# A change to a kernel

A Trainium2 kernel in raw Bass. Each change is traced through the code before it is run; then its result is given, and at the end why.

## The inputs

From the reference program:

~~~python
kernel_name = 'mk_perceiver_d2_seqx_r4_9c1bb4'
~~~

The reference program's inputs, by name, type and shape:

~~~text
x: float32 [1, 256, 512]
ctx_2048: float32 [1, 4096, 512]
mask_BxS2_bk0: bool [1, 4096]
L0_attn_wq: float32 [512, 512]
L0_attn_wk: float32 [512, 512]
L0_attn_wv: float32 [512, 512]
L0_attn_wo: float32 [512, 512]
L0_ffn_gate_w: float32 [32, 512]
L0_ffn_w11: float32 [32, 256, 512]
L0_ffn_w33: float32 [32, 256, 512]
L0_ffn_w22: float32 [32, 512, 256]
L0_ffn_sw1: float32 [512, 512]
L0_ffn_sw2: float32 [512, 512]
L0_ffn_sw3: float32 [512, 512]
L1_attn_Wq: float32 [2048, 512]
L1_attn_bq: float32 [2048]
L1_attn_Wk: float32 [512, 512]
L1_attn_bk: float32 [512]
L1_attn_Wv: float32 [512, 512]
L1_attn_bv: float32 [512]
L1_attn_Wo: float32 [512, 2048]
L1_attn_bo: float32 [512]
L1_attn_key_weights: float32 [32]
L1_ffn_gate_w: float32 [512, 8]
L1_ffn_w_gate: float32 [8, 512, 352]
L1_ffn_w_up: float32 [8, 512, 352]
L1_ffn_w_down: float32 [8, 352, 512]
L1_ffn_sw_gate: float32 [512, 704]
L1_ffn_sw_up: float32 [512, 704]
L1_ffn_sw_down: float32 [704, 512]
~~~

## The kernel

This version passes the check below. Parts that the changes do not touch are left out, as marked.

~~~python
from contextlib import ExitStack
import concourse.bass as bass
from concourse import mybir
F32 = mybir.dt.float32
BF16 = mybir.dt.bfloat16
F32R = mybir.dt.float32r
ALU = mybir.AluOpType
ACT = mybir.ActivationFunctionType
AX = mybir.AxisListType
P = 128
T = 256
TA = T // P
D = 512
DC = D // P
S2 = 4096
# ... lines 16 to 21 stand in the diff
XT = XS // P
XHA = P // XC
XSCALE = 0.25
KR = 3 * XC + 2
XK = XS // 2
# ... lines 27 to 33 left out
LAGP = 7
PVLAG = 2
TURN_UNIT = 4
TURN_AT = 2 * (XP + TURN_UNIT - LAGP)
S_BANKS = [4, 5, 7]
class Count:
    def __init__(self, sem):
        self.sem, self.n = sem, 0
    def inc(self, ins, by=1):
# ... lines 43 to 47 left out
class Area:
    def __init__(self, nc, lo, hi):
        self.nc, self.base, self.hi = nc, lo, hi
    def at(self, kib, name, shape, dt=F32):
        n = size(dt)
        for d in shape[1:]:
            n *= d
        assert self.base + kib * 1024 + n <= self.hi, (name, kib, n)
        self.end = kib + n / 1024
        return self.nc.alloc_sbuf_tensor_at(name, shape, dt, offset=self.base + int(kib * 1024))
# ... lines 58 to 66 left out
    def sem(name):
        return ctx.enter_context(nc.semaphore(name))
    g.sem = sem
    g.bank = ctx.enter_context(nc.psum_tensor("bank", [P, 8, 512], F32))
    g.ident = sb("ident", [P, P])
    g.identb = sb("identb", [P, P], BF16)
# ... lines 73 to 87 left out
    g.area = Area(nc, base, base + g.arena_size)
# ... lines 89 to 97 left out
def norm_dve(g, dve, k, link):
    nc = g.nc
    for a in range(TA):
        ins = nc.vector.bn_stats(g.stats[:, a, :], g.X[:, a, :])
    link(ins)
    for a in range(TA):
        ins = nc.vector.bn_aggr(g.mv[:, a, :], g.stats[:, a, :])
# ... lines 105 to 113 left out
    for a in range(TA):
        nc.vector.tensor_scalar(g.xn[:, a, :], g.X[:, a, :], g.mv[:, a, 0:1], g.rstd[:, a, :],
                                ALU.subtract, ALU.mult).then_inc(g.xn_ready, 1)
# ... lines 117 to 121 left out
def norm_turn_act(g, act, k):
    for a in range(TA):
        act.wait_ge(g.xn_turned, TA * (k - 1) + a + 1)
        g.nc.scalar.copy(g.xnT[:, :, a * P:a * P + P],
                         g.bank[:, 6 + a, :].rearrange("p (d t) -> p d t", d=DC)).then_inc(g.xnT_ready, 1)
# ... lines 127 to 132 left out
def cross_attention_0(g, x, ctx_rows, ctx_vt, first_loads):
    nc, sem, bank, ident, X, xn = g.nc, g.sem, g.bank, g.ident, g.X, g.xn
    dve_step = g.dve_step
    at = g.area.at
    kst = at(32, "kst", [P, 2, XK], F32R)
    qst = at(64, "qst", [P, XH, D], F32R)
# ... lines 139 to 148 left out
    identr = at(172.5, "identr", [P, P], F32R)
# ... lines 150 to 166 left out
    negmax_turned = sem("negmax_turned")
    negmax_stacked = sem("negmax_stacked")
# ... lines 169 to 181 left out
    with nc.Block() as block:
        @block.sync
        def _(sp):
# ... lines 185 to 191 left out
            def load_stack(h, half):
                if half == 0:
                    sp.wait_ge(split_stored, 16 * h + 16)
                if h >= 2:
                    sp.wait_ge(scores, XT * (h - 2) + XT // 2 * (half + 1))
                for row, part in K_ROWS:
                    keys = kscratch[h, part].rearrange("(c s) n -> c (s n)", c=XC)
                    for j in range(2):
                        lo = half * XK // 2
                        sp.dma_start(kst[64 * j + row:64 * j + row + XC, h % 2, lo:lo + XK // 2].bitcast(F32),
                                     keys[:, j * XK + lo:j * XK + lo + XK // 2]).then_inc([stack_lo, stack_hi][half][h % 2], 16)
            def load_q(h):
                for row, part in Q_ROWS:
                    for j in range(2):
                        sp.dma_start(qst[64 * j + row:64 * j + row + XC, h, :].bitcast(F32),
                                     qsplit[XC * (h % XHA):XC * (h % XHA) + XC, part, h // XHA, :].bitcast(F32)).then_inc(stack_lo[h % 2], 16)
# ... lines 208 to 237 left out
            sp.wait_ge(scores, XT * (XH - 1))
            sp.wait_ge(o_stored[0], 16 * XH // 2)
            sp.wait_ge(o_stored[1], 16 * (XH // 2 - 1))
            for h in range(XH - 1):
                load_nd(h)
            sp.wait_ge(o_copied, XH)
            sp.dma_start(oscratch[XH - 1], osb[:, 1, :]).then_inc(o_stored[1], 16)
            sp.wait_ge(o_stored[1], 16 * XH // 2)
            load_nd(XH - 1)
        @block.gpsimd
        def _(pool):
            for j in range(2):
                nc.gpsimd.memset(qst[64 * j + 32:64 * j + 34, 0, :].bitcast(F32), 0.0).then_inc(const_set, 1)
# ... lines 251 to 256 left out
            for j in range(2):
                nc.gpsimd.memset(kst[64 * j + 32:64 * j + 34, 0, 0:XK // 2].bitcast(F32), 1.0).then_inc(const_set, 1)
            pool.wait_ge(const_set, 4)
            def split(h):
# ... lines 261 to 265 left out
                nc.gpsimd.tensor_tensor(ksplit[:, 1, :], kraw[:, h % 2, :], ksplit[:, 0, :].bitcast(F32),
                                        ALU.subtract).then_inc(split_step, 1)
# ... lines 268 to 275 left out
            for j in range(2):
                nc.gpsimd.memset(kst[64 * j + 32:64 * j + 34, 0, XK // 2:XK].bitcast(F32), 1.0).then_inc(const_set, 1)
# ... lines 278 to 280 left out
            for j in range(2):
                nc.gpsimd.memset(kst[64 * j + 32:64 * j + 34, 1, :].bitcast(F32), 1.0).then_inc(const_set, 1)
            for j in range(2):
                nc.gpsimd.memset(qst[64 * j + 32:64 * j + 34, 1:XH, :].bitcast(F32), 0.0).then_inc(const_set, 1)
            pool.wait_ge(const_set, 10)
            nc.gpsimd.tensor_copy(identr[:, :], ident[:, :]).then_inc(g.ident_ready, 1)
            pool.wait_ge(g.ident_ready, 3)
            nc.gpsimd.tensor_copy(g.identb[:, :], ident[:, :]).then_inc(g.ident_ready, 1)
# ... lines 289 to 294 left out
            for h in range(XH):
# ... lines 296 to 301 left out
                nc.gpsimd.tensor_tensor(nsplit[:, :, 33:98:64], both, nsplit[:, :, 32:97:64].bitcast(F32),
                                        ALU.subtract).then_inc(nsplit_step, 1)
# ... lines 304 to 308 left out
        def _(dve):
            def link(ins):
                dve.wait_ge(dve_step.sem, dve_step.inc(ins))
            dve.wait_ge(x_loaded, 16)
            norm_dve(g, dve, 0, link)
            for a in range(TA):
                dve.wait_ge(g.xn_ready, a + 1)
                nc.vector.tensor_copy(qsplit[:, 0, a], xn[:, a, :]).then_inc(qsplit_ready, 1)
                dve.wait_ge(qsplit_ready, 2 * a + 1)
                nc.vector.tensor_tensor(qsplit[:, 1, a], xn[:, a, :], qsplit[:, 0, a].bitcast(F32), ALU.subtract).then_inc(qsplit_ready, 1)
            for h in range(XH):
                for r in range(XP):
                    dve.wait_ge(pre_scores, XP * h + r + 1)
                    nc.vector.tensor_reduce(pm[:, h % 2, r % 4, r // 4:r // 4 + 1], bank[:, 2 * (r % 2):2 * (r % 2) + 2, :],
                                            AX.XY, ALU.max).then_inc(pre_reduced, 1)
                dve.wait_ge(pre_reduced, XP * (h + 1))
                nc.vector.tensor_reduce(negmax[:, h % 2, :], pm[:, h % 2], AX.X, ALU.max, negate=True).then_inc(negmax_ready, 1)
            for a in range(TA):
                dve.wait_ge(nd_loaded[a], 16 * XHA)
                for q in range(1, 4):
                    link(nc.vector.tensor_tensor(nd[a][:, 0], nd[a][:, 0], nd[a][:, q], ALU.add))
                link(nc.vector.reciprocal(nd[a][:, 1, 1, :], nd[a][:, 0, 1, :]))
                link(nc.vector.tensor_tensor(nd[a][:, 0, 0, :], nd[a][:, 0, 0, :], nd[a][:, 1, 1, :], ALU.mult))
                nc.vector.tensor_tensor(X[:, a, :], X[:, a, :], nd[a][:, 0, 0, :], ALU.add).then_inc(x_final, 1)
            dve.wait_ge(x_final, TA)
        @block.scalar
        def _(act):
            def copy_o(h):
                act.wait_ge(pv_done, XG * (h + 1))
                if h >= 2:
                    act.wait_ge(o_stored[h % 2], h // 2 * 16)
                nc.scalar.copy(osb[:, h % 2, :], bank[:, 6, :]).then_inc(o_copied, 1)
            def stack_negmax(h):
                act.wait_ge(negmax_turned, h + 1)
                for j in range(2):
                    rows = slice(64 * j + 32, 64 * j + 34)
                    nc.scalar.copy(qst[rows, h, :], bank[rows, s_bank(h - 1, TURN_AT), :]).then_inc(negmax_stacked, 1)
            act.wait_ge(kraw_loaded[0], 16)
            nc.scalar.copy(ksplit[:, 0, :], kraw[:, 0, :]).then_inc(split_step, 1)
            norm_act(g, act, 0)
            for row, part in Q_ROWS:
                act.wait_ge(qsplit_ready, part + 1)
                for j in range(2):
                    nc.scalar.dma_start(qst[64 * j + row:64 * j + row + XC, 0, :].bitcast(F32),
                                        qsplit[0:XC, part, 0, :].bitcast(F32)).then_inc(stack_lo[0], 16)
            stack_negmax(0)
            for h in range(XH):
                for n in range(XT):
                    if n == TURN_AT and h < XH - 1:
                        stack_negmax(h + 1)
                    act.wait_ge(scores, XT * h + n + 1)
                    if n % 4 == 0 and not (h == 0 and n < PR):
                        act.wait_ge(pv_done, XG * h + n // 4 + 1 - PR // 4)
                    nc.scalar.activation(probs[:, (XT * h + n) % PR, :], bank[:, s_bank(h, place(n)), :], ACT.Exp,
                                         scale=XSCALE).then_inc(probs_ready, 1)
                    if n == 4 and h > 0:
                        copy_o(h - 1)
            copy_o(XH - 1)
        @block.tensor
        def _(pe):
# ... lines 369 to 391 left out
            def score(h, n):
# ... lines 393 to 399 left out
                nc.tensor.matmul(bank[:, s_bank(h, slot), :], kst[64 * j:64 * j + KR, h % 2, m * P:m * P + P],
                                 qst[64 * j:64 * j + KR, h, :], start=True, stop=True).then_inc(scores, 1)
            def pv(h, q, half):
                cols = slice(D // 2 * half, D // 2 * half + D // 2)
                if half == 0:
# ... lines 405 to 409 left out
                for e in range(4):
                    n = 4 * q + e
                    ins = nc.tensor.matmul(bank[32 * e:32 * e + 32, 6, cols], vext[:, h % 2, chunk(n), :], probs[:, (XT * h + n) % PR, cols],
                                           start=q == 0 and half == 0, stop=q == XG - 1 and half == 1)
                if half == 1:
                    ins.then_inc(pv_done, 1)
            def late_score(h, n):
                s = n - 2 * LAGP
                if 0 <= s < XT and h < XH:
# ... lines 419 to 421 left out
            def late_values(h, i):
                q, half = divmod(i - LAGP - 1 - PVLAG, 2)
                if 0 <= q and h < XH:
                    pv(h, q, half)
                elif q < 0 and h > 0:
                    pv(h - 1, XG + q, half)
# ... lines 428 to 434 stand in the diff
            pe.wait_ge(const_set, 12)
            pe.wait_ge(g.ident_ready, 3)
            for h in range(XH):
                for i in range(XP):
                    if i == TURN_UNIT:
                        turn(h)
                    for e in range(2):
# ... lines 442 to 458 stand in the diff
    jobs = [("k", 0, a) for a in range(TA)] + [("v", 0, a) for a in range(TA)]
    jobs += [("q", c, a) for c in range(NQ // 512) for a in range(TA)]
    at = lambda kib, what, shape: area_at(kib, f"{name}_{what}", shape)
# ... lines 462 to 466 left out
    qT = at(kib + 20, "qT", [P, q_tiles, T])
    kT = at(2 * kib + 20, "kT", [P, 4, T])
    soft = at(2 * kib + 24, "soft", [P, SR, 3 * P])
# ... lines 470 to 476 stand in the diff
    rden = g.rden
    proj_done = sem(name + "_proj_done")
    rot_step = Count(sem(name + "_rot_step"))
# ... lines 480 to 493 left out
    wo_hi = sem(name + "_wo_hi")
    wo_lo = sem(name + "_wo_lo")
    out_done = sem(name + "_out_done")
    rot_jobs = [j for j, (kind, c, a) in enumerate(jobs) if kind != "v"]
    v_jobs = [j for j, (kind, c, a) in enumerate(jobs) if kind == "v"]
    with nc.Block() as block:
        @block.sync
        def _(sp):
            first_loads(sp)
            if later_loads:
                sp.wait_ge(proj_done, len(jobs))
                later_loads(sp)
        @block.tensor
        def _(pe):
            norm_turn_pe(g, pe, k)
            pe.wait_ge(g.xnT_ready, TA * k)
            for s, n in loaded:
                pe.wait_ge(s, n)
            def project(j):
                kind, c, a = jobs[j]
                if j >= 4:
                    if jobs[j - 4][0] == "v":
# ... lines 516 to 518 left out
                for d in range(DC):
                    ins = nc.tensor.matmul(bank[:, j % 4, :], g.xnT[:, d, a * P:a * P + P],
                                           w[kind][:, d, 512 * c:512 * c + 512], start=d == 0, stop=d == DC - 1)
                ins.then_inc(proj_done, 1)
            def turn(r):
                kind, c, a = jobs[rot_jobs[r]]
                pe.wait_ge(rotated, r + 1)
                if r >= 2:
                    pe.wait_ge(turn_copied, r - 1)
                src = (ktok if kind == "k" else qtok)[:, a, 512 * c:512 * c + 512]
# ... lines 529 to 534 stand in the diff
                while r < len(rot_jobs) and rot_jobs[r] <= j - 2:
                    turn(r)
# ... lines 537 to 543 stand in the diff
                    pe.wait_ge(maxed, 2 * n - 2)
                b, r0, q, kt = bank[:, n % 2, :], dk * (n % per), n // per, kv_tile_of(n)
                nc.tensor.matmul(b[:, 0:P], qT[r0:r0 + dk, q, 0:P], kT[r0:r0 + dk, kt, 0:P], start=True, stop=True)
                nc.tensor.matmul(b[:, P:3 * P], qT[r0:r0 + dk, q, P:T], kT[r0:r0 + dk, kt, :],
                                 start=True, stop=True).then_inc(s_ready, 1)
            def turn_probs(n):
# ... lines 550 to 552 left out
                for f in range(3):
                    ins = nc.tensor.transpose(bank[:, 2 + n % 2, f * P:f * P + P], soft[:, n % SR, f * P:f * P + P], g.ident[:, :])
                ins.then_inc(p_turned, 1)
            def values(n):
                pe.wait_ge(pt_copied, n + 1)
                q, r0, v0 = n // per, dk * (n % per), v_col_of(n)
                if n % per == 0 and q >= 2:
                    pe.wait_ge(ao_lo, q - 1)
                b = bank[r0:r0 + dk, 4 + q % 2, :]
# ... lines 562 to 571 stand in the diff
                    keep_busy()
                if 0 <= n - SR + 1 < heads:
                    turn_probs(n - SR + 1)
# ... lines 575 to 581 stand in the diff
                        pe.wait_ge(ao_lo, q_tiles if q else q_tiles - 1)
                    cols = slice(a * P, a * P + P)
                    for n, (l, r) in enumerate(((aohi, wo_high), (aolo, wo_high), (aohi, wo_rest))):
                        ins = nc.tensor.matmul(bank[:, 6 + a, :], l[:, q, cols], r[:, q, :],
                                               start=q == 0 and n == 0, stop=q == q_tiles - 1 and n == 2)
                ins.then_inc(out_done, 1)
        @block.vector
        def _(dve):
# ... lines 590 to 592 left out
            def rotate(r):
                kind, c, a = jobs[rot_jobs[r]]
                j = rot_jobs[r]
                dve.wait_ge(proj_done, j + 1)
# ... lines 597 to 602 left out
                cos = tab[:, a, 0, :].unsqueeze(1).to_broadcast([P, 512 // dk, dk])
# ... lines 604 to 625 left out
            for r in range(len(rot_jobs)):
                rotate(r)
                if r == 1:
                    for a in range(TA):
                        j = v_jobs[a]
                        dve.wait_ge(proj_done, j + 1)
# ... lines 632 to 635 left out
            def mask_max(n):
                dve.wait_ge(s_ready, n + 1)
                if n >= SR:
                    dve.wait_ge(p_turned, n - SR + 1)
                if n >= 2:
                    dve.wait_ge(exp_done, 2 * n - 2)
                for a, cols in enumerate((slice(0, P), slice(P, 3 * P))):
                    nc.vector.tensor_tensor_reduce(soft[:, n % SR, cols], bank[:, n % 2, cols], g.causal[:, cols], -1.0, HIGHEST,
                                                   ALU.add, ALU.min, nmax[:, n % 2, a:a + 1]).then_inc(maxed, 1)
            def invert(n):
# ... lines 646 to 648 left out
                nc.vector.tensor_scalar(soft[:, n % SR, 0:P], soft[:, n % SR, 0:P], rden[:, n % 2, 0:1], None, ALU.mult)
                nc.vector.tensor_scalar(soft[:, n % SR, P:3 * P], soft[:, n % SR, P:3 * P], rden[:, n % 2, 1:2], None,
                                        ALU.mult).then_inc(normed, 1)
            def rest_ao(q):
# ... lines 653 to 658 stand in the diff
                if 0 <= n - 1 < heads:
# ... lines 660 to 682 stand in the diff
            norm_turn_act(g, act, k)
            for r in range(len(rot_jobs)):
                kind, c, a = jobs[rot_jobs[r]]
                act.wait_ge(turned, r + 1)
                dst = kT if kind == "k" else qT
                nc.scalar.copy(dst[:, 4 * c:4 * c + 4, a * P:a * P + P],
                               bank[:, 4 + r % 2, :].rearrange("p (f t) -> p f t", f=4)).then_inc(turn_copied, 1)
            def exps(n):
                act.wait_ge(maxed, 2 * n + 2)
                if n >= 2:
                    act.wait_ge(inverted, n - 1)
                for a, cols in enumerate((slice(0, P), slice(P, 3 * P))):
                    nc.scalar.activation(soft[:, n % SR, cols], soft[:, n % SR, cols], ACT.Exp, scale=-1.0, bias=nmax[:, n % 2, a:a + 1],
                                         accum_out=denom[:, n % 2, a:a + 1]).then_inc(exp_done, 1)
            def copy_turned(n):
                act.wait_ge(p_turned, n + 1)
                if n >= 2:
                    act.wait_ge(pv_done, n - 1)
                nc.scalar.copy(turned_sb[:, n % 2, :], bank[:, 2 + n % 2, 0:3 * P]).then_inc(pt_copied, 1)
# ... lines 702 to 724 stand in the diff
    ahi = at(parts_at + 6, "ahi", [P, 4, T], F32R)
    alo = at(parts_at + 10, "alo", [P, 4, T], F32R)
    xhi = at(parts_at + 14, "xhi", [P, DC, T], F32R)
    xlo = at(parts_at + 18, "xlo", [P, DC, T], F32R)
    gates = Gates()
    gates.z = at(parts_at + 22, "z", [P, TA, E])
    gates.s = at(parts_at + 22.25, "s", [P, TA, E])
    gates.c = at(parts_at + 22.5, "c", [P, TA, E])
    gates.t = at(parts_at + 22.75, "t", [P, TA, E])
    gates.r = at(parts_at + 23, "r", [P, TA, E])
    gates.g8 = at(parts_at + 23.25, "g8", [P, TA, 8])
    gates.m = at(parts_at + 23.375, "m", [P, TA, 8])
    gates.one = at(parts_at + 23.5, "one", [P, TA, 1])
    gates.gt = at(0, "gt", [P, TA, E])
    gates.eq = at(0.25, "eq", [P, TA, E])
    gates.pre = at(0.5, "pre", [P, TA, E])
    gates.m8 = at(0.75, "m8", [P, TA, 8])
    cT = at(parts_at + 23.625, "cT", [E, T])
    cscratch = nc.dram_tensor(name + "_cscratch", [E, T], F32, kind="Internal").ap()
# ... lines 744 to 747 left out
    c_turned = sem(name + "_c_turned")
    c_copied = sem(name + "_c_copied")
    c_stored = sem(name + "_c_stored")
    c_first = sem(name + "_c_first")
# ... lines 752 to 759 stand in the diff
    act_made = sem(name + "_act_made")
    act_hi = sem(name + "_act_hi")
    act_ready = sem(name + "_act_ready")
    down_done = sem(name + "_down_done")
    def over_units(eng, step):
        for n in range(2):
            for j in range(U):
                step(n, n, j)
        for n in range(2, 6):
            for j in range(U):
                step(n, n % 4, j)
        if E > 8:
            with eng.Fori(1, E // 4 - 1) as i:
                for s in range(2, 6):
                    for j in range(U):
                        step(i * 4 + s, s % 4, j)
        for n in range(N - 4, N):
            for j in range(U):
                step(n, n % 4, j)
    def place(s, j):
        return (U * s + j) % 4
    def later(n, s, j, d):
        q, jj = divmod(j + d, U)
        if isinstance(n, int) and n + q >= N:
            return None
        return n + q, (s + q) % 4, jj
    def cut_high(act, n, s, j):
        if j == 0:
            act.wait_ge(raw_loaded[s % 2], (n - s % 2) * 8 + 16)
        if not (isinstance(n, int) and n < R):
            act.wait_ge(down_done, (n - R) * U + (j + 1))
        nc.scalar.copy(hi[s % R][:, j, :], raw[s % 2][:, j, :]).then_inc(w_hi, 1)
    def cut_rest(dve, n, s, j):
        dve.wait_ge(w_hi, n * U + (j + 1))
        nc.vector.tensor_tensor(lo[s % R][:, j, :], raw[s % 2][:, j, :], hi[s % R][:, j, :].bitcast(F32),
                                ALU.subtract).then_inc(w_lo, 1)
    with nc.Block() as block:
# ... lines 797 to 804 left out
        def _(sp):
            first_loads(sp)
            for n in range(2, N):
                if n == 4:
                    spread_c(sp)
                sp.wait_ge(w_lo, U * (n - 1))
                sp.dma_start(raw[n % 2][:, :, :].rearrange("p u w -> p (u w)"), wall[n]).then_inc(raw_loaded[n % 2], 16)
            if later_loads:
                later_loads(sp)
        @block.tensor
        def _(pe):
# ... lines 816 to 825 left out
            def down(n, s, j, last=False):
# ... lines 827 to 830 left out
                for a in range(TA):
                    for p, (l, w) in enumerate(((ahi, hi[s % R]), (alo, hi[s % R]), (ahi, lo[s % R]))):
                        ins = nc.tensor.matmul(bank[:, 4 + a, :], l[0:r, b, a * P:a * P + P], w[0:r, j, dn:dn + D],
                                               start=isinstance(n, int) and n == 0 and j == 0 and p == 0, stop=last and p == 2,
                                               skip_group_check=True)
                ins.then_inc(down_done, 1)
            def step(n, s, j):
                b, u, r = place(s, j), n * U + j, rows[j]
                pe.wait_ge(w_lo, u + 1)
                if not (isinstance(n, int) and u < 4):
                    pe.wait_ge(act_made, u - 3)
                for m in range(2):
                    for d in range(DC):
                        c = (m * DC + d) * P
                        for p, (w, xs) in enumerate(((hi[s % R], xhi), (hi[s % R], xlo), (lo[s % R], xhi))):
                            ins = nc.tensor.matmul(bank[0:r, b, m * T:m * T + T], w[:, j, c:c + r], xs[:, d, :],
                                                   start=d == 0 and p == 0, stop=d == DC - 1 and p == 2)
                ins.then_inc(gu_ready, 1)
                if isinstance(n, int) and u == AHEAD - 2:
                    pe.wait_ge(c_ready, 1)
                    for a in range(TA):
                        ins = nc.tensor.transpose(bank[0:E, 7, a * P:a * P + P], gates.c[:, a, :], g.ident[:, :])
# ... lines 853 to 855 left out
                elif not (isinstance(n, int) and n == 0):
                    down(n - 1, (s - 1) % 4, U - 2 + j)
            over_units(pe, step)
            down(N - 1, (N - 1) % 4, U - 2)
# ... lines 860 to 871 stand in the diff
            else:
                act.wait_ge(z_ready, 1)
                nc.scalar.activation(gates.s[:, :, :], bank[:, 6, 0:TA * E].rearrange("p (a e) -> p a e", a=TA), ACT.Exp,
                                     scale=-1.0).then_inc(gate_exp, 1)
            def step(n, s, j):
                b, u, r = place(s, j), n * U + j, rows[j]
                act.wait_ge(gu_ready, u + 1)
                if not (isinstance(n, int) and u < 4):
                    act.wait_ge(act_made, u - 3)
                nc.scalar.activation(silu[0:r, b, :], bank[0:r, b, 0:T], ACT.Silu).then_inc(silu_ready, 1)
                act.wait_ge(act_made, u + 1)
                if not (isinstance(n, int) and u < 4):
                    act.wait_ge(down_done, u - 3)
                nc.scalar.copy(ahi[0:r, b, :], acts[0:r, b % 2, :]).then_inc(act_hi, 1)
                if later(n, s, j, AHEAD):
                    cut_high(act, *later(n, s, j, AHEAD))
            over_units(act, step)
        @block.vector
        def _(dve):
# ... lines 891 to 899 stand in the diff
                dve.wait_ge(z_ready, 1)
                if choose == "softmax":
                    link(nc.vector.tensor_copy(G.z[:, :, :], bank[:, 6, 0:TA * E].rearrange("p (a e) -> p a e", a=TA)))
                    link(nc.vector.tensor_reduce(G.one[:, :, :], G.z[:, :, :], AX.X, ALU.max))
                    nc.vector.tensor_tensor(G.t[:, :, :], G.z[:, :, :], G.one[:, :, :].to_broadcast([P, TA, E]),
                                            ALU.subtract).then_inc(gate_in, 1)
# ... lines 906 to 908 left out
                    link(nc.vector.tensor_tensor(G.s[:, :, :], G.s[:, :, :], G.one[:, :, :].to_broadcast([P, TA, E]), ALU.mult))
                else:
                    dve.wait_ge(gate_exp, 1)
                    link(nc.vector.tensor_copy(G.z[:, :, :], bank[:, 6, 0:TA * E].rearrange("p (a e) -> p a e", a=TA)))
                    link(nc.vector.tensor_scalar(G.s[:, :, :], G.s[:, :, :], 1.0, None, ALU.add))
                    link(nc.vector.reciprocal(G.s[:, :, :], G.s[:, :, :]))
                def keep_top(out, val, n, top):
# ... lines 916 to 918 left out
                    least = G.m8[:, :, top - 1:top].to_broadcast([P, TA, n])
# ... lines 920 to 924 left out
                    link(nc.vector.tensor_tensor(pre, pre, G.one[:, :, :].to_broadcast([P, TA, n]), ALU.add))
# ... lines 926 to 928 left out
                if choose == "softmax":
                    keep_top(G.r[:, :, :], G.z, E, 2)
                    nc.vector.tensor_tensor(G.c[:, :, :], G.s[:, :, :], G.r[:, :, :], ALU.mult).then_inc(c_ready, 1)
                else:
# ... lines 933 to 935 left out
                    link(nc.vector.tensor_scalar(G.g8[:, :, :], G.m[:, :, :], 1.0, 1e30, ALU.subtract, ALU.mult))
                    for op, row in ((ALU.mult, G.m), (ALU.add, G.g8)):
                        for a in range(TA):
                            link(nc.vector.tensor_tensor(z4[:, a], z4[:, a], row[:, a, :].unsqueeze(2).to_broadcast([P, 8, 4]), op))
                    keep_top(G.r[:, :, :], G.z, E, 6)
# ... lines 941 to 943 left out
                    link(nc.vector.tensor_tensor(G.c[:, :, :], G.c[:, :, :], G.one[:, :, :].to_broadcast([P, TA, E]), ALU.mult))
# ... lines 945 to 947 left out
            nc.vector.tensor_copy(cT[:, :], bank[0:E, 7, 0:T]).then_inc(c_copied, 1)
            def step(n, s, j):
                b, u, r = place(s, j), n * U + j, rows[j]
                shared = isinstance(n, int) and n < 2
                dve.wait_ge(silu_ready, u + 1)
                if not shared:
                    c = cb[0:r, bass.ds(n - 2, 1), :].rearrange("p e t -> p (e t)")
                    nc.vector.tensor_tensor(silu[0:r, b, :], silu[0:r, b, :], c, ALU.mult).then_inc(weighted, 1)
                    dve.wait_ge(weighted, u - (2 * U - 1))
# ... lines 957 to 963 stand in the diff
                    dve.wait_ge(down_done, u - 3)
                nc.vector.tensor_tensor(alo[0:r, b, :], acts[0:r, b % 2, :], ahi[0:r, b, :].bitcast(F32),
                                        ALU.subtract).then_inc(act_ready, 1)
                if isinstance(n, int) and n == 1 and j == U - 1:
                    dve.wait_ge(c_first, 16)
                if isinstance(n, int) and n == 5 and j == U - 1:
                    dve.wait_ge(c_spread, 16)
            over_units(dve, step)
            dve.wait_ge(down_done, U * N)
            for a in range(TA):
                link(nc.vector.tensor_tensor(X[:, a, :], X[:, a, :], bank[:, 4 + a, :], ALU.add))
def cross_attention_1(g, k, ctxT, ctxT_loaded, ctx_chunks, mask, first_loads, later_loads):
    nc, sem, bank, X = g.nc, g.sem, g.bank, g.X
    at = g.area.at
    M = S2
    MC = M // 512
    MI = M // T
    MP = 4
# ... lines 982 to 984 left out
    xhi = at(52, "x1_xhi", [P, DC, T], F32R)
    xlo = at(56, "x1_xlo", [P, DC, T], F32R)
# ... lines 987 to 1005 left out
    w_hi = sem("x1_w_hi")
    w_lo = sem("x1_w_lo")
# ... lines 1008 to 1017 left out
    with nc.Block() as block:
        @block.sync
        def _(sp):
            sp.dma_start(mask8[:, :], mask.partition_broadcast(P)).then_inc(mask_loaded, 16)
            first_loads(sp)
            for c in range(MC):
                if c in (4, 5):
                    sp.wait_ge(s_ready, TA * (c - 4) + TA)
                if c == 6:
                    sp.wait_ge(s_masked, TA * MC)
                sp.dma_start(nat[c][:, :, :], ctx_chunks[c]).then_inc(nat_loaded[c], 16)
            later_loads(sp)
        @block.tensor
        def _(pe):
            norm_turn_pe(g, pe, k)
            pe.wait_ge(x_lo, 1)
            for c in range(MC):
                pe.wait_ge(w_lo, c + 1)
# ... lines 1036 to 1053 left out
            def read(i):
                c = i // 2
                pe.wait_ge(p_lo, i + 1)
                if i % 2 == 0:
                    pe.wait_ge(w_lo, MC + c + 1)
                for t in range(2):
                    m = 2 * i + t
                    for a in range(TA):
                        cols = slice(a * P, a * P + P)
# ... lines 1063 to 1072 left out
        def _(dve):
            def link(ins):
                dve.wait_ge(g.dve_step.sem, g.dve_step.inc(ins))
            def cut_rest(c):
                x, rest, _ = chunk(c)
                dve.wait_ge(w_hi, c + 1)
                nc.vector.tensor_tensor(rest[:, :, :], x[:, :, :], whi[c % 2][:, :, :].bitcast(F32),
                                        ALU.subtract).then_inc(w_lo, 1)
# ... lines 1081 to 1083 left out
            nc.vector.tensor_tensor(xlo[:, :, :], g.xnT[:, :, :], xhi[:, :, :].bitcast(F32), ALU.subtract).then_inc(x_lo, 1)
# ... lines 1085 to 1101 left out
            for i in range(MI):
                dve.wait_ge(p_hi, i + 1)
                nc.vector.tensor_tensor(plo[:, i % 4].rearrange("p t n -> p (t n)"), bank[:, 4 + i % 2, :],
                                        phi[:, i % 4].rearrange("p t n -> p (t n)").bitcast(F32), ALU.subtract).then_inc(p_lo, 1)
# ... lines 1106 to 1117 left out
        def _(act):
            def cut_high(c):
                x, _, loaded = chunk(c)
                act.wait_ge(loaded, 16)
                if 2 <= c < MC + 2:
                    act.wait_ge(s_ready, TA * (c - 1))
                elif c >= MC + 2:
                    act.wait_ge(pv_done, 2 * (c - MC - 1))
                nc.scalar.copy(whi[c % 2][:, :, :], x[:, :, :]).then_inc(w_hi, 1)
            def exps(q):
                for a in range(TA):
                    cols = slice(q * M // MP, (q + 1) * M // MP)
                    nc.scalar.activation(pr[:, a, cols], pr[:, a, cols], ACT.Exp, scale=SC, bias=nmx[:, a:a + 1],
                                         accum_out=sums[:, a, q:q + 1]).then_inc(exp_done, 1)
            norm_act(g, act, k)
            cut_high(0)
            norm_turn_act(g, act, k)
            act.wait_ge(g.xnT_ready, TA * k)
            nc.scalar.copy(xhi[:, :, :], g.xnT[:, :, :]).then_inc(x_hi, 1)
            for c in range(1, MC + 1):
                cut_high(c)
            act.wait_ge(maxed, 1)
            exps(0)
            for i in range(MI):
                act.wait_ge(p_turned, i + 1)
                if i >= 4:
                    act.wait_ge(pv_done, i - 3)
                nc.scalar.copy(phi[:, i % 4].rearrange("p t n -> p (t n)"), bank[:, 4 + i % 2, :]).then_inc(p_hi, 1)
                if i == 0:
                    cut_high(MC + 1)
                    exps(1)
                elif i % 2 and 3 <= i < MI - 1:
                    cut_high(MC + (i + 1) // 2)
                if i in (3, 6):
                    exps(2 + i // 6)
H0, K0 = 16, 32
H1, K1, KV1 = 32, 64, 8
E0, I0 = 32, 256
E1, I1 = 8, 352
BIAS = 512 + 512 + 2048 + D
def perceiver(nc, ins, out):
    with ExitStack() as ctx:
        g = setup(nc, ctx)
        sem, at = g.sem, g.area.at
# ... lines 1162 to 1172 left out
        w_attn0_loaded = sem("w_attn0_loaded")
        raw0 = [at(kib, f"raw0_{s}", [P, I0 // P, 2 * DC * P + D]) for s, kib in enumerate((156, 168))]
        raw0_loaded = [sem(f"raw0_loaded{s}") for s in range(2)]
# ... lines 1176 to 1189 left out
        def loads_a(sp, part):
            sp.dma_start(w_attn0[:, part], ins["w_attn0"][:, part]).then_inc(w_attn0_loaded, 16)
            if part:
# ... lines 1193 to 1197 left out
        def loads_b(sp):
            for n in range(2):
                sp.dma_start(raw0[n][:, :, :].rearrange("p u w -> p (u w)"), ins["wall0"][n]).then_inc(raw0_loaded[n], 16)
# ... lines 1201 to 1210 left out
            sp.dma_start(bias1[:, :], ins["bias1"].partition_broadcast(P)).then_inc(bias1_loaded, 16)
            sp.dma_start(wo1[:, :, :], ins["wo1"]).then_inc(wo1_loaded, 16)
            load_raw1(sp, 0)
# ... lines 1214 to 1227 stand in the diff
                   {"q": wq1, "k": wk1, "v": wv1, "o": wo1},
                   at(94, "wo1_high", [P, 16, D], F32R), at(130, "wo1_rest", [P, 16, D], F32R), {"q": table1[:, 0], "k": table1[:, 1]}, kw1,
                   {"k": b[:, 0:512], "v": b[:, 512:1024], "q": b[:, 1024:3072], "o": b[:, 3072:]},
# ... lines 1231 to 1237 stand in the diff
            def _(sp):
                sp.dma_start(out.rearrange("(a p) d -> p a d", p=P), g.X[:, :, :]).then_inc(out_stored, 16)
                sp.wait_ge(out_stored, 16)
def kernel(**inputs):
# ... lines 1242 to 1263 left out
    def all_experts(gate, up, down, width):
        n, U = gate.shape[0], -(-width // P)
        out = np.zeros((n, P, U, 2 * DC * P + D), down.dtype)
        for m, w in enumerate((gate, up)):
            wide = np.zeros((n, D, U * P), w.dtype)
# ... lines 1269 to 1308 left out
    ins = {n: nc.dram_tensor(n, a.shape, mybir.dt.from_np(a.dtype), kind="ExternalInput").ap() for n, a in arrays.items()}
# ... lines 1310 to 1313 left out
~~~

## The check

Each version is built for the chip and then run in the instruction-level simulator with its race detector on. The run must end, and the outputs must be finite and agree with the reference within bounds. A version can fail by a data race, a semaphore race, a deadlock, NaN or inf, wrong values, a read of memory that it has not written, or a refusal by the build. The simulator fills memory that was never written with NaN and refuses most reads of bytes that still belong to an earlier tile.

## Change 1, to the kernel above

~~~diff
--- before.py
+++ after.py
@@ -16,6 +16,7 @@
 EPS = 1e-5
 HIGHEST = 3.4e38
 SR = 3
+WU = 2 * DC * P + D
 XH = 16
 XC = T // XH
 XS = S2 * D // T
@@ -428,7 +429,9 @@
             def keep_busy(i):
                 if i == 0:
                     pe.wait_ge(pre_reduced, XP * XH)
-                nc.tensor.matmul(bank[:, i % 4, :], identr[:, :], identr[:, :].unsqueeze(1).to_broadcast([P, 4, P]), start=True, stop=True)
+                for j in range(2):
+                    nc.tensor.matmul(bank[:, 2 * (i // 2 % 2) + j, :], qst[64 * j:64 * j + KR, XH - 2, 0:P],
+                                     kst[64 * j:64 * j + KR, (XH - 1) % 2, 0:512], start=True, stop=True)
             for r in range(XP):
                 for j in (1, 0):
                     pre(0, r, j)
@@ -442,17 +445,17 @@
                         late_score(h, 2 * i + e)
                         if h < XH - 1:
                             pre(h + 1, i, 1 - e)
-                    if h == XH - 1:
+                    if h == XH - 1 and i % 2 == 0:
                         keep_busy(i)
                     late_values(h, i)
             for i in range(LAGP + 1 + PVLAG):
                 for e in range(2):
                     late_score(XH, 2 * i + e)
-                if i < LAGP:
+                if i < LAGP and i % 2 == 0:
                     keep_busy(XP + i)
                 late_values(XH, i)
 def self_attention(g, k, name, heads, dk, q_tiles, kv_tile_of, v_col_of, pairs, w, wo_high, wo_rest, table, kw, bias, area_at,
-                   loaded, wo_loaded, first_loads, later_loads):
+                   loaded, wo_loaded, first_loads, later_loads, ahead=None):
     nc, sem, bank, X = g.nc, g.sem, g.bank, g.X
     per = P // dk
     NQ = q_tiles * P
@@ -470,7 +473,7 @@
     turned_sb = rot[:, 0:2].rearrange("p a b n -> p (a b n)")[:, 0:2 * 3 * P].rearrange("p (r n) -> p r n", r=2)
     aohi = area_at(0, f"{name}_aohi", [P, q_tiles, T], F32R)
     aolo = area_at(kib + 20, f"{name}_aolo", [P, q_tiles, T], F32R)
-    OC = q_tiles // 4
+    tile_heads = heads // q_tiles
     small = g.small
     nmax = small[:, 0:2]
     denom = small[:, 2:4]
@@ -529,6 +532,10 @@
                 for f in range(4):
                     ins = nc.tensor.transpose(bank[:, 4 + r % 2, f * P:f * P + P], src[:, f * P:f * P + P], g.ident[:, :])
                 ins.then_inc(turned, 1)
+            def keep_busy(times=2):
+                wide = g.identb[:, :].unsqueeze(1).to_broadcast([P, 4, P])
+                for i in range(times):
+                    nc.tensor.matmul(bank[:, 7, :], g.identb[:, :], wide, start=True, stop=True)
             r = 0
             for j in range(len(jobs)):
                 project(j)
@@ -537,7 +544,9 @@
                     r += 1
             for r in range(r, len(rot_jobs)):
                 turn(r)
+                keep_busy(6)
             pe.wait_ge(turn_copied, len(rot_jobs))
+            keep_busy(4)
             pe.wait_ge(v_copied, TA)
             def scores(n):
                 if n >= 2:
@@ -562,10 +571,6 @@
                 nc.tensor.matmul(b[:, 0:T], vtok[:, 0, v0:v0 + dk], turned_sb[:, n % 2, 0:T], start=True, stop=False)
                 nc.tensor.matmul(b[:, P:T], vtok[:, 1, v0:v0 + dk], turned_sb[:, n % 2, T:3 * P],
                                  start=False, stop=True).then_inc(pv_done, 1)
-            def keep_busy():
-                wide = g.identb[:, :].unsqueeze(1).to_broadcast([P, 4, P])
-                for i in range(2):
-                    nc.tensor.matmul(bank[:, 7, :], g.identb[:, :], wide, start=True, stop=True)
             for n in range(heads + SR):
                 if n < heads:
                     scores(n)
@@ -575,7 +580,7 @@
                     keep_busy()
                 if 0 <= n - SR < heads:
                     values(n - SR)
-            pe.wait_ge(wo_lo, OC)
+            pe.wait_ge(wo_lo, q_tiles)
             for a in range(TA):
                 for q in range(q_tiles):
                     if a == 0 and q in (0, q_tiles - 1):
@@ -653,6 +658,19 @@
                 dve.wait_ge(ao_hi, q + 1)
                 nc.vector.tensor_tensor(aolo[:, q, :], bank[:, 4 + q % 2, 0:T], aohi[:, q, :].bitcast(F32),
                                         ALU.subtract).then_inc(ao_lo, 1)
+            def rest_ahead(piece):
+                rings, raw, _ = ahead
+                (k, j), half = divmod(piece // 2, 2), piece % 2
+                cols = slice(WU // 2 * half, WU // 2 * half + WU // 2)
+                dve.wait_ge(rings.w_hi, piece // 2 + 1)
+                ins = nc.vector.tensor_tensor(rings.lo[k][:, j, cols], raw[k][:, j, cols], rings.hi[k][:, j, cols].bitcast(F32),
+                                              ALU.subtract)
+                if half == 1:
+                    ins.then_inc(rings.w_lo, 1)
+            def rest_wo(q):
+                dve.wait_ge(wo_hi, q + 1)
+                nc.vector.tensor_tensor(wo_rest[:, q, :], w["o"][:, q, :], wo_high[:, q, :].bitcast(F32),
+                                        ALU.subtract).then_inc(wo_lo, 1)
             for n in range(heads + SR + 2):
                 if n < heads:
                     mask_max(n)
@@ -660,23 +678,16 @@
                     invert(n - 1)
                 if 0 <= n - SR - 1 < heads and (n - SR - 1) % per == per - 1:
                     rest_ao((n - SR - 1) // per)
+                if 0 <= n - SR < heads and (n - SR) % tile_heads == 0:
+                    rest_wo((n - SR) // tile_heads)
+                if ahead and n >= 4 and n % 4 < 2 and n < heads + 2:
+                    rest_ahead(2 * (n // 4 - 1) + n % 4)
             if bias is not None:
                 for a in range(TA):
                     link(nc.vector.tensor_tensor(X[:, a, :], X[:, a, :], bias["o"], ALU.add))
             for a in range(TA):
                 dve.wait_ge(out_done, a + 1)
                 link(nc.vector.tensor_tensor(X[:, a, :], X[:, a, :], bank[:, 6 + a, :], ALU.add))
-        @block.gpsimd
-        def _(pool):
-            for s, n in wo_loaded:
-                pool.wait_ge(s, n)
-            pool.wait_ge(proj_done, len(jobs))
-            for c in range(OC):
-                part = slice(4 * c, 4 * c + 4)
-                nc.gpsimd.tensor_copy(wo_high[:, part, :], w["o"][:, part, :]).then_inc(wo_hi, 1)
-                pool.wait_ge(wo_hi, c + 1)
-                nc.gpsimd.tensor_tensor(wo_rest[:, part, :], w["o"][:, part, :], wo_high[:, part, :].bitcast(F32),
-                                        ALU.subtract).then_inc(wo_lo, 1)
         @block.scalar
         def _(act):
             norm_act(g, act, k)
@@ -702,23 +713,42 @@
             def high_ao(q):
                 act.wait_ge(pv_done, per * q + per)
                 nc.scalar.copy(aohi[:, q, :], bank[:, 4 + q % 2, 0:T]).then_inc(ao_hi, 1)
+            def high_ahead(piece):
+                rings, raw, raw_loaded = ahead
+                (k, j), half = divmod(piece // 2, 2), piece % 2
+                cols = slice(WU // 2 * half, WU // 2 * half + WU // 2)
+                act.wait_ge(raw_loaded[k], 16)
+                ins = nc.scalar.copy(rings.hi[k][:, j, cols], raw[k][:, j, cols])
+                if half == 1:
+                    ins.then_inc(rings.w_hi, 1)
+            for s, n in wo_loaded:
+                act.wait_ge(s, n)
             for n in range(heads + SR + 1):
                 if n < heads:
                     exps(n)
+                    if n % tile_heads == 0:
+                        nc.scalar.copy(wo_high[:, n // tile_heads, :], w["o"][:, n // tile_heads, :]).then_inc(wo_hi, 1)
+                    if ahead and n % 2 == 1:
+                        high_ahead(n // 2)
                 if 0 <= n - SR + 1 < heads:
                     copy_turned(n - SR + 1)
                 if 0 <= n - SR < heads and (n - SR) % per == per - 1:
                     high_ao((n - SR) // per)
-def experts(g, k, name, E, width, choose, gate_w, gate_loaded, raw, raw_loaded, wall, cb, parts_at, hi_at, lo_at, AHEAD,
+class Rings:
+    def __init__(self, g, name, width, hi_at, lo_at):
+        U = -(-width // P)
+        self.hi = [g.area.at(s, f"{name}_hi{n}", [P, U, WU], F32R) for n, s in enumerate(hi_at)]
+        self.lo = [g.area.at(s, f"{name}_lo{n}", [P, U, WU], F32R) for n, s in enumerate(lo_at)]
+        self.w_hi = g.sem(name + "_w_hi")
+        self.w_lo = g.sem(name + "_w_lo")
+def experts(g, k, name, E, width, choose, gate_w, gate_loaded, raw, raw_loaded, wall, cb, parts_at, rings, AHEAD, DONE,
             first_loads, later_loads):
     nc, sem, bank, X = g.nc, g.sem, g.bank, g.X
     rows = [min(P, width - u * P) for u in range(-(-width // P))]
     U = len(rows)
     N = E + 2
-    WU = 2 * DC * P + D
     at = lambda kib, what, shape, dt=F32: g.area.at(kib, f"{name}_{what}", shape, dt)
-    hi = [at(s, f"hi{n}", [P, U, WU], F32R) for n, s in enumerate(hi_at)]
-    lo = [at(s, f"lo{n}", [P, U, WU], F32R) for n, s in enumerate(lo_at)]
+    hi, lo, w_hi, w_lo = rings.hi, rings.lo, rings.w_hi, rings.w_lo
     R = len(hi)
     silu = at(parts_at, "silu", [P, 4, T])
     acts = at(parts_at + 4, "acts", [P, 2, T])
@@ -752,8 +782,6 @@
     c_spread = sem(name + "_c_spread")
     x_hi = sem(name + "_x_hi")
     x_lo = sem(name + "_x_lo")
-    w_hi = sem(name + "_w_hi")
-    w_lo = sem(name + "_w_lo")
     gu_ready = sem(name + "_gu_ready")
     silu_ready = sem(name + "_silu_ready")
     weighted = sem(name + "_weighted")
@@ -860,12 +888,16 @@
             down(N - 1, (N - 1) % 4, U - 1, last=True)
         @block.scalar
         def _(act):
-            for d in range(AHEAD):
+            for d in range(DONE, min(DONE + 1, AHEAD)):
                 cut_high(act, *later(0, 0, 0, d))
             norm_act(g, act, k)
+            for d in range(DONE + 1, min(DONE + 2, AHEAD)):
+                cut_high(act, *later(0, 0, 0, d))
             norm_turn_act(g, act, k)
             act.wait_ge(g.xnT_ready, TA * k)
             nc.scalar.copy(xhi[:, :, :], g.xnT[:, :, :]).then_inc(x_hi, 1)
+            for d in range(DONE + 2, AHEAD):
+                cut_high(act, *later(0, 0, 0, d))
             if choose == "softmax":
                 act.wait_ge(gate_in, 1)
                 nc.scalar.activation(gates.s[:, :, :], gates.t[:, :, :], ACT.Exp).then_inc(gate_exp, 1)
@@ -891,9 +923,11 @@
             def link(ins):
                 dve.wait_ge(g.dve_step.sem, g.dve_step.inc(ins))
             norm_dve(g, dve, k, link)
+            for d in range(DONE, min(DONE + 1, AHEAD - 1)):
+                cut_rest(dve, *later(0, 0, 0, d))
             dve.wait_ge(x_hi, 1)
             nc.vector.tensor_tensor(xlo[:, :, :], g.xnT[:, :, :], xhi[:, :, :].bitcast(F32), ALU.subtract).then_inc(x_lo, 1)
-            for d in range(AHEAD - 1):
+            for d in range(DONE + 1, AHEAD - 1):
                 cut_rest(dve, *later(0, 0, 0, d))
             G = gates
             def gate():
@@ -957,7 +991,7 @@
                 if not (isinstance(n, int) and u < 2):
                     dve.wait_ge(act_hi, u - 1)
                 nc.vector.tensor_tensor(acts[0:r, b % 2, :], silu[0:r, b, :], bank[0:r, b, T:2 * T], ALU.mult).then_inc(act_made, 1)
-                if later(n, s, j, AHEAD - 1):
+                if later(n, s, j, AHEAD - 1) and not (isinstance(n, int) and u + AHEAD - 1 < DONE):
                     cut_rest(dve, *later(n, s, j, AHEAD - 1))
                 dve.wait_ge(act_hi, u + 1)
                 if not (isinstance(n, int) and u < 4):
@@ -1214,14 +1248,16 @@
         def later_e(sp):
             load_raw1(sp, 1)
         smalls = (small_loaded, 16 * 7)
+        rings0 = Rings(g, "e0", I0, (69, 81, 93, 57), (105, 117, 129, 141))
         cross_attention_0(g, ins["x"], ins["ctx_rows"], ins["ctx_vt"], loads_a)
         self_attention(g, 1, "a0", H0, K0, 4, lambda n: n // 4, lambda n: K0 * n, True,
                    {"q": w_attn0[:, 0], "k": w_attn0[:, 1], "v": w_attn0[:, 2], "o": w_attn0[:, 3]},
                    at(0, "wo0_high", [P, 4, D], F32R), at(24, "wo0_rest", [P, 4, D], F32R),
                    {"q": table0[:, 0], "k": table0[:, 1]}, None, None, lambda kib, n, s, dt=F32: at(32 + kib, n, s, dt),
-                   [smalls, (w_attn0_loaded, 64)], [(w_attn0_loaded, 64)], loads_b, None)
+                   [smalls, (w_attn0_loaded, 64)], [(w_attn0_loaded, 64)], loads_b, None,
+                   (rings0, raw0, raw0_loaded))
         experts(g, 2, "e0", E0, I0, "sigmoid", gate0, [smalls], raw0, raw0_loaded, ins["wall0"], cb0, 32,
-                (57, 69, 81, 93), (105, 117, 129, 141), 4, lambda sp: None, None)
+                rings0, 4, 4, lambda sp: None, None)
         cross_attention_1(g, 3, ctxT, ctxT_loaded, ins["ctx_chunks"], ins["mask"], first_d, loads_d)
         b = bias1[:, :]
         self_attention(g, 4, "a1", H1, K1, 16, lambda n: n // 8, lambda n: K1 * (2 * (n // 8) + n % 2), False,
@@ -1231,7 +1267,7 @@
                    lambda kib, n, s, dt=F32: at(kib, n, s, dt), [smalls, (bias1_loaded, 16), (qkv1_loaded, 48)],
                    [(wo1_loaded, 16)], loads_e, later_e)
         experts(g, 5, "e1", E1, I1, "softmax", gate1, [smalls], raw1, raw1_loaded, ins["wall1"], cb1, 8,
-                (33, 51), (94, 112), 3, lambda sp: None, None)
+                Rings(g, "e1", I1, (33, 51), (94, 112)), 3, 0, lambda sp: None, None)
         out_stored = sem("out_stored")
         with nc.Block() as block:
             @block.sync
~~~

### Trace

1. The diff, hunk by hunk.
 - `WU` becomes a module constant, 2·4·128+512 = 1536.
 - Cross-attention 0 `keep_busy`: two F32R matmuls from `qst[...XH-2]` and `kst[...]` into banks 0..3, called on even `i` only.
 - `self_attention`: new `ahead`; `OC` replaced by `tile_heads`; PE `keep_busy` moved up and called after late turns; the final wait is `wo_lo >= q_tiles`.
 - DVE: `rest_ahead`, `rest_wo`. The gpsimd block is removed.
 - ACT: `high_ahead`, the `wo_high` copies and the `wo_loaded` waits.
 - New `Rings`; `experts` takes `rings, AHEAD, DONE`; the first cuts are redistributed.
 - Calls: `rings0` has hi (69,81,93,57) and lo (105,117,129,141); e0 gets 4,4 and e1 gets 3,0.

2. Cross-attention `keep_busy`, operands. KR = 50; rows 64j..64j+49, lhsT width 128, moving width 512. These are the shapes `score` issues, with start partitions 0 and 64. Are the bytes written? kst slot 1 columns 0:512 belong to h=15. `pre(h + 1, ...)` scored h=15 throughout the h=14 trip, so its rows are in. Rows 32:34 of the kst slots come from memsets that increment `const_set`; PE waits for 12. For qst[14], rows 32:34 get `stack_negmax(14)`, and the h=14 scores issued before h=15 consume them. Choosing qst[15] would have met ACT's `stack_negmax(15)` at unit 4; index 14 avoids that.

3. Can anything overwrite these while they are read? SP starts `load_nd` after `scores >= XT * (XH - 1)`, so `nd` may lie in memory that h=0..14 used. `nd[a]` is [P,4,2,512], 16 KiB each; its address lines are left out. qst[14] is KiB 92..94 and the kst read is KiB 48..50, a slot live for h=15 anyway. The printed code does not put `nd` there; this stays a small residue.

4. Banks in that helper. i=0 gives 0,1; i=2 gives 2,3; i=30 gives 2,3; the tail's 32..38 repeats the pattern. Row tile j always meets bank parity j, so two row tiles never share a bank, which is the collision the Trainium skill's PSUM page warns of between TensorE writes. The DVE readers of banks 0..3 are closed by `pe.wait_ge(pre_reduced, XP * XH)` at i=0, which still runs since 0 is even. The score banks are 4, 5, 7 and values use 6.

5. PE `keep_busy` in self-attention writes bank 7 earlier than before. Bank 7 held the turned xn for a=1, read by ACT in `norm_turn_act`. `pe.wait_ge(g.xnT_ready, TA * k)` precedes every projection, so that read is over. Projections use 0..3 and turns 4,5. The output matmul later takes bank 7 with start=True on the same engine. `identb` was written in the first block. Closed.

6. Removed pool block: its opening waits were `wo_loaded` and `proj_done`. ACT now waits for `wo_loaded` itself. Is `proj_done` lost? The first `wo_high` copy follows `exps(0)`, which waits `maxed >= 2`; `mask_max(0)` waits `s_ready >= 1`, incremented by a PE matmul after all projections. The skill's TensorE page says MATMULs complete in program order. The ordering survives, for DVE's rotations too.

7. Counts for wo. a0: 16 heads, 4 tiles, tile_heads 4; ACT copies at n=0,4,8,12 and DVE `rest_wo` at n=3,7,11,15. a1: 32/16 = 2; ACT at n=0..30 even, DVE at n=3,5,...,33, inside range(37). `wo_lo` ends at 4 and 16, equal to `q_tiles`. At DVE n=7, `wo_hi >= 2` needs ACT's n=4 after `exps(4)`, which needs only earlier DVE work. The PE wait on `wo_lo` also covers `wo_high`, since each subtraction follows `wo_hi`.

8. The ahead pieces. ACT runs `high_ahead` at n=1,3,...,15, pieces 0..7: (k,j) = (0,0),(0,1),(1,0),(1,1), two 768-column halves each. `w_hi` rises at n=3,7,11,15. DVE runs at n=4,5,8,9,12,13,16,17, pieces 0..7, with n < 18. At n=4 it waits `w_hi >= 1`, from ACT n=3. ACT reaches that after `copy_turned(0)`, needing `p_turned` 1, hence `normed` 1 from DVE n=1, and after `exps(3)`, needing `mask_max(3)`. At n=16 it waits `w_hi >= 3`, made at ACT n=11. No cycle. The first half carries no increment, but ACT and DVE queues are strict FIFO by the skill's PSUM page, and no reader takes it before the second half's increment.

9. Does the ring memory collide with live a0 tiles? With qT of 4 tiles × 1 KiB, the layout gives kib = 4. `soft` sits at 32 + 2·4 + 24 = 64 and holds 3·384·4 = 4608 bytes, ending at 68.5. hi[0] starts at 69, so 512 bytes remain. hi[0..1] fill 69..93, lo[0..1] 105..129, each 2·1536·4 = 12 KiB; raw0 is at 156..180. hi[3] at 57 overlaps `soft`, but only two slots (k = 0,1) are written during a0. The addresses of `w_attn0` and `table0` are left out; their q, k, v parts would be dead by then, and only the o part could matter.

10. e0 with AHEAD=4, DONE=4. ACT's three ranges are range(4,4), range(5,4), range(6,4), all empty. DVE's are range(4,3) and range(5,3), empty. ACT at u=0 cuts unit 4, making `w_hi` 5 after waiting `raw_loaded[0] >= 32`. DVE at u=0 would cut unit 3; 0+3 < 4 skips it. At u=1 it cuts unit 4, waiting `w_hi >= 5`. `w_lo` then becomes 5, matching PE's `u + 1`. Is SP's refill early? n=2 waits `w_lo >= 2` and n=3 waits 4, both already true, and units 0..3 have been read by then.

11. e1 with AHEAD=3, DONE=0, U=3. ACT cuts d=0, then after norm d=1, then after xhi d=2. DVE cuts d=0 before `x_hi` and d=1 after. `cut_rest(0)` needs only `w_hi` 1, made before `norm_act`. In the steps, DVE's first cut is unit 2, waiting `w_hi` 3. The order of units is kept. hi (33,51) and lo (94,112) hold their old addresses.

12. Names: `Rings` creates `e0_w_hi` and the tensors once; the old definitions in `experts` are deleted. F32R output from copy and subtract is the form `cut_high` and `cut_rest` already use.

13. Weighing: no count, bank or order breaks. The riskiest access is ACT's write to hi[0] beside `soft`, closed by 68.5 < 69 KiB. What remains are unseen addresses (`nd`, `w_attn0`), where a data race would be the form of failure. The forecast is a pass.

Verdict before the run: it passes the check (chance of passing: 82 in 100).

### Result

The version passed the check. It also gave the right result on a Trainium2 chip.

## Why change 1 passed

A near version failed with a data race:

~~~text
RaceCondition: Single-core race (core 0)
READ(qst_78) without proper synchronization with prior op WRITE(qst_78) which is Activation instruction #1008, but this READ is only synchronized with Activation instructions through #1007.
Prior Instruction I-4171 : ACT TensorCopy wait:S[negmax_turned]>=16 out=[dt.float32r@qst_78_set+269824:[[8192, 2], [1, 512]]] in=[dt.float32@bank_set+134656:[[4096, 2], [1, 512]]]  update:S[negmax_stacked]++1
[cut]
~~~

From that version to this one:

~~~diff
--- before.py
+++ after.py
@@ -431,5 +431,5 @@
                     pe.wait_ge(pre_reduced, XP * XH)
                 for j in range(2):
-                    nc.tensor.matmul(bank[:, 2 * (i // 2 % 2) + j, :], qst[64 * j:64 * j + KR, XH - 1, 0:P],
+                    nc.tensor.matmul(bank[:, 2 * (i // 2 % 2) + j, :], qst[64 * j:64 * j + KR, XH - 2, 0:P],
                                      kst[64 * j:64 * j + KR, (XH - 1) % 2, 0:512], start=True, stop=True)
             for r in range(XP):
~~~

The easiest break is cross-attention 0's `keep_busy`, which reads the query stack without a wait of its own. Its stationary operand is `qst[64 * j:64 * j + KR, XH - 2, 0:P]`, with KR = 50, so it includes rows 32 and 33, which ACT's `stack_negmax` rewrites for each h.

`stack_negmax(15)` waits for `negmax_turned` 16. The loop calls `turn(h)` at unit `TURN_UNIT` = 4, so that write falls inside trip 15. Scores of h = 15 begin only at unit `LAGP` = 7. `keep_busy` runs on even units from unit 0. Its calls at units 0 and 2 come before `turn(15)` on PE, so the write, which waits for that turn, follows them. The call at unit 4 comes after `turn(15)`, and no printed wait holds it until this write is done.

`XH - 2` selects entry 14. Its maxima were turned in trip 14, and its scores run from trip 14's unit 7 to trip 15's unit 6. The wait that guards those scores is among the left-out lines.

The near version differs only in `XH - 1`. Its message names the ACT copy with `wait:S[negmax_turned]>=16`, which updates `negmax_stacked`. The read is synchronized only through #1007, while that write is #1008. Only `keep_busy`'s operand differs, so the reader is one of its matmuls. The message calls the write the prior one, so the call comes after `turn(15)`; the first such call is at unit 4.

The deciding rule comes from the message: a PE read needs a wait covering ACT's latest write of the same bytes.

The trace in hindsight. The forecast was right. Step 2 decided it: it contrasts index 14 with qst[15], which "would have met ACT's `stack_negmax(15)` at unit 4", and the near version's message bears that out.

Step 8 is false at "At n=16 it waits `w_hi >= 3`, made at ACT n=11". There the piece is 2·(16//4 − 1) + 0 = 6, so the wait is `w_hi >= 4`, made at ACT n=15. There is still no cycle: before that increment ACT needs `maxed` 32, given by DVE n=15, and `copy_turned(12)`, fed by DVE n=13.

Step 2 rested partly on the unseen wait before scores. Step 3 left the address of `nd` open and step 9 that of `w_attn0`; the pass settles both for these versions.

To carry over. When filler matmuls on PE borrow a live operand, check which engine still rewrites any row of the chosen entry, and whether PE has already waited for that write at the filler's first call, not just at the first real use.
